# A change to a kernel

A Trainium2 kernel in Tile. Each change is traced through the code before it is run; then its result is given, and at the end why.

## The kernel

This version passes the check below.

~~~python
from contextlib import ExitStack
import concourse.bass as bass
import concourse.tile as tile
from concourse import mybir
from concourse.masks import make_identity
from concourse._compat import with_exitstack
F32 = mybir.dt.float32
AF = mybir.ActivationFunctionType
ALU = mybir.AluOpType
AX = mybir.AxisListType
PSUM = bass.MemoryType.PSUM
P = 128
H = 8
HF = 16
EPS = 1e-5
TINY = 1e-24
class InOrder:
    def __init__(self, tc, engine):
        self._tc, self._engine = tc, engine
    def __getattr__(self, name):
        method = getattr(self._engine, name)
        return lambda *args, **kw: self._tc.keep_in_program_order(method(*args, **kw))
@with_exitstack
def gated_block_kernel(
    ctx: ExitStack,
    tc: tile.TileContext,
    x: bass.AP,
    cx: bass.AP,
    g_xattn: bass.AP,
    g_ffn: bass.AP,
    ln_g: bass.AP,
    ln_b: bass.AP,
    w_in: bass.AP,
    wp_w1: bass.AP,
    wp_b1: bass.AP,
    wp_ln_g: bass.AP,
    wp_ln_b: bass.AP,
    wp_w2: bass.AP,
    wp_b2: bass.AP,
    w_out: bass.AP,
    b_out: bass.AP,
    Wq: bass.AP,
    Wk: bass.AP,
    Wv: bass.AP,
    Wo: bass.AP,
    Wff: bass.AP,
    out: bass.AP,
):
    nc = tc.nc
    B, S, D = x.shape
    M = cx.shape[1]
    NT = S // P
    NTOK = B * S
    NCTX = B * M
    GB = 4
    HD = H * P
    const = ctx.enter_context(tc.tile_pool(name="const", bufs=1))
    pa = ctx.enter_context(tc.tile_pool(name="pa", bufs=2))
    sw = ctx.enter_context(tc.tile_pool(name="sw", bufs=1))
    ps = ctx.enter_context(tc.tile_pool(name="ps", bufs=3, space=PSUM))
    ps_s = ctx.enter_context(tc.tile_pool(name="ps_s", bufs=2, space=PSUM))
    ps_z = ctx.enter_context(tc.tile_pool(name="ps_z", bufs=1, space=PSUM))
    pe, act, dve, pool = (
        InOrder(tc, e) for e in (nc.tensor, nc.scalar, nc.vector, nc.gpsimd)
    )
    x_v = x.rearrange("b (p t) d -> p b t d", t=NT)
    o_v = out.rearrange("b (p t) d -> p b t d", t=NT)
    c_v = cx.rearrange("b m d -> (b m) d")
    ident = const.tile([P, P], F32, name="ident")
    make_identity(nc, ident)
    ones = const.tile([P, P], F32, name="ones")
    dve.memset(ones, 1.0)
    nhalf = const.tile([P, 16], F32, name="nhalf")
    dve.memset(nhalf, -0.5)
    nquart = const.tile([P, H], F32, name="nquart")
    dve.memset(nquart, -0.25)
    phalf = const.tile([H, 1], F32, name="phalf")
    dve.memset(phalf, 0.5)
    gcol = const.tile([P, 2], F32, name="gcol")
    bcol = const.tile([P, 2], F32, name="bcol")
    with nc.allow_non_contiguous_dma(reason="256 values, once"):
        act.dma_start(out=gcol, in_=ln_g.rearrange("(c p) -> p c", p=P))
        act.dma_start(out=bcol, in_=ln_b.rearrange("(c p) -> p c", p=P))
    gates = const.tile([P, 2], F32, name="gates")
    act.dma_start(out=gates[:, 0:1], in_=g_xattn.partition_broadcast(P))
    act.dma_start(out=gates[:, 1:2], in_=g_ffn.partition_broadcast(P))
    winT = const.tile([P, 2, HD], F32, name="winT")
    woutT = const.tile([P, H, D], F32, name="woutT")
    ffw = {}
    for name in ("q", "k", "v"):
        ffw[name] = const.tile([P, 2, D], F32, name=f"w_{name}")
    w_of = const.tile([P, 2, 2 * D], F32, name="w_of")
    kT_all = const.tile([P, 2, NCTX], F32, name="kT_all")
    mv_x = const.tile([P, B * NT, 2], F32, name="mv_x")
    rstd_x = const.tile([P, B * NT], F32, name="rstd_x")
    nmr_x = const.tile([P, B * NT], F32, name="nmr_x")
    aw = const.tile([P, 2, H], F32, name="aw")
    tg = const.tile([P, 2], F32, name="tg")
    def rsqrt_of(r, v):
        rows, n = v.shape
        pool.tensor_tensor(r, v, nhalf[0:rows, 0:n], ALU.pow)
    def rsqrt(src, v, n, tag, rows=P, least=None):
        r = src.tile([rows, n], F32, tag=tag, name=tag)
        if least is None:
            pool.tensor_scalar(r, v, EPS, None, ALU.add)
        else:
            pool.tensor_scalar(r, v, least, None, ALU.max)
        rsqrt_of(r, r)
        return r
    def mm_tile():
        return ps.tile([P, 512], F32, tag="mm", name="mm")
    def head_stats(src, rows, n, tag):
        st = pa.tile([rows, n, 6], F32, tag=f"{tag}st", name=f"{tag}st")
        for i in range(n):
            dve.bn_stats(st[:, i, :], src(i))
        t = pa.tile([rows, 4, n], F32, tag=f"{tag}t", name=f"{tag}t")
        s, d, m2, n2 = (t[:, i, :] for i in range(4))
        dve.tensor_tensor(s, st[:, :, 1], st[:, :, 4], ALU.add)
        dve.tensor_tensor(d, st[:, :, 1], st[:, :, 4], ALU.subtract)
        dve.tensor_tensor(m2, st[:, :, 2], st[:, :, 5], ALU.add)
        dve.scalar_tensor_tensor(d, d, P / 4.0, d, ALU.mult, ALU.mult)
        dve.scalar_tensor_tensor(s, s, P / 4.0, s, ALU.mult, ALU.mult)
        dve.tensor_tensor(m2, m2, d, ALU.add)
        dve.tensor_tensor(n2, m2, s, ALU.add)
        dve.tensor_scalar(d, m2, P - 1.0, None, ALU.add)
        dve.reciprocal(d, d)
        return m2, n2, d
    def transpose_in(src):
        pt = mm_tile()
        for t in range(NT):
            for c in range(2):
                pe.transpose(
                    pt[:, c * S + t * P : c * S + (t + 1) * P],
                    src[:, t, c * P : (c + 1) * P],
                    ident,
                )
        return pt
    fvx = []
    nrx = const.tile([P, 4, 2 * H], F32, name="nrx")
    kept = [{} for _ in range(B)]
    given = set()
    def run(b, stage, *which):
        key = (b, stage.__name__, which)
        if key not in given:
            given.add(key)
            stage(b, *which)
    def load_x(b):
        xt = pa.tile([P, NT, D], F32, tag="x", name="x", bufs=8)
        nc.sync.dma_start(out=xt, in_=x_v[:, b])
        return xt
    def load_queries(b):
        kept[b]["x"] = load_x(b)
    def norm_inputs(b):
        xn = pa.tile([P, NT, D], F32, tag="xn", name="xn", bufs=1)
        for t in range(NT):
            i = b * NT + t
            pool.tensor_scalar(
                xn[:, t, :], kept[b]["x"][:, t, :], mv_x[:, i, 0:1], rstd_x[:, i : i + 1],
                ALU.subtract, ALU.mult,
            )
        kept[b]["xn"] = xn
    def transpose_inputs(b):
        k = kept[b]
        pt = transpose_in(k["xn"])
        xT = pa.tile([P, 2, S], F32, tag="xTc", name="xTc", bufs=1)
        for c in range(2):
            act.activation(
                xT[:, c, :], pt[:, c * S : (c + 1) * S], AF.Identity,
                bias=bcol[:, c : c + 1], scale=gcol[:, c : c + 1],
            )
        k["xTc"] = xT
    def halves_due(b):
        def least(b):
            return 2 * ((min(b, B - 1) * M + M - 1) // P + 1)
        return max(least(b), (least(b) + least(b + 1) + 1) // 2) if b >= 0 else 0
    def key_features(b):
        for half in range(halves_due(b - 1), halves_due(b)):
            i, hh = half // 2, half % 2
            rows = min(P, NCTX - i * P)
            if not fvx:
                for tag in ("wA", "wB"):
                    t = sw.tile([P, 2, HD], F32, tag=tag, name="fvx")
                    fvx.extend(t[:, j, :] for j in range(2))
            fv = fvx[i % 4][0:rows]
            pf = mm_tile()
            for c in range(2):
                pe.matmul(
                    pf[0:rows, :], lhsT=kT_all[:, c, i * P : i * P + rows],
                    rhs=winT[:, c, hh * 512 : (hh + 1) * 512],
                    start=(c == 0), stop=(c == 1),
                )
            act.copy(fv[:, hh * 512 : (hh + 1) * 512], pf[0:rows, :])
    def measure_keys(b):
        for i in range(halves_due(b - 1) // 2, halves_due(b) // 2):
            rows = min(P, NCTX - i * P)
            fv = fvx[i % 4][0:rows]
            nr = nrx[0:rows, i % 4, :]
            m2, n2, rt = head_stats(lambda h: fv[:, h * P : (h + 1) * P], rows, H, "k")
            pool.tensor_tensor(nr[:, 0:H], n2, nquart[0:rows], ALU.pow)
            dve.scalar_tensor_tensor(nr[:, H : 2 * H], m2, P - 1.0, rt, ALU.min, ALU.mult)
    def align_keys(b):
        k = kept[b]
        k["fv"] = sw.tile([P, 4, D], F32, tag="ct", name="fv", bufs=2).rearrange(
            "p a d -> p (a d)"
        )[0:M]
        k["nr"] = pa.tile([M, 2 * H], F32, tag="nr", name="nr")
        at = 0
        while at < M:
            i, row = divmod(b * M + at, P)
            n = min(P - row, M - at)
            nc.sync.dma_start(out=k["fv"][at : at + n], in_=fvx[i % 4][row : row + n])
            nc.sync.dma_start(out=k["nr"][at : at + n], in_=nrx[row : row + n, i % 4, :])
            at += n
    MA = 64
    MR = M - MA
    SL = MA + 32
    def weigh_keys(b):
        k = kept[b]
        k["dk"] = pa.tile([M, H // 2, 2, SL], F32, tag="dk", name="dk", bufs=1)
        pool.tensor_tensor(k["nr"], k["nr"], aw[0:M].rearrange("p w h -> p (w h)"), ALU.mult)
    def scale_keys(b):
        k = kept[b]
        dve.tensor_tensor(
            k["dk"],
            eyes.unsqueeze(1).to_broadcast([M, H // 2, 2, SL]),
            k["nr"][:, 0:H].rearrange("m (g i) -> m g i", i=2).unsqueeze(3).to_broadcast(
                [M, H // 2, 2, SL]
            ),
            ALU.mult,
        )
        for i in range(2):
            dve.tensor_copy(
                k["dk"][:, :, i, M + 16 * i], k["nr"][:, H + i : 2 * H : 2]
            )
    def transpose_keys(b, hh):
        k = kept[b]
        if hh == 0:
            k["fvT"] = pa.tile([P, H, SL], F32, tag="fvT", name="fvT", bufs=2)
        pt = mm_tile()
        for i in range(4):
            h = hh * 4 + i
            pe.matmul(
                pt[:, i * SL : (i + 1) * SL], lhsT=k["fv"][:, h * P : (h + 1) * P],
                rhs=k["dk"][:, h // 2, h % 2, :], start=True, stop=True,
            )
        out = k["fvT"][:, hh * 4 : hh * 4 + 4, :].rearrange("p h m -> p (h m)")
        (act.copy if hh == 0 else dve.tensor_copy)(out, pt[:, 0 : 4 * SL])
    def paired(pt, k, pair, rhs):
        for c in range(2):
            for i in range(2):
                h = 4 * pair + 2 * c + i
                pe.matmul(
                    pt[MA * i : MA * (i + 1), c * S : (c + 1) * S],
                    lhsT=k["fvT"][:, h, 0:MA], rhs=rhs[:, h, :], start=True, stop=True,
                )
    def key_outputs(b, pair):
        k = kept[b]
        if "vw" not in k:
            k["vw"] = pa.tile([P, 5, D], F32, tag="vw", name="vw", bufs=2)
        pg = mm_tile()
        if pair < 2:
            paired(pg, k, pair, woutT)
            out = k["vw"][:, 2 * pair : 2 * pair + 2, :].rearrange("p g c -> p (g c)")
            (act.copy if pair == 0 else dve.tensor_copy)(out, pg)
            return
        for i in (1, 0):
            for j in range(4):
                n = 32 if i else MR + 1
                pe.matmul(
                    pg[32 * j : 32 * j + n, 0:D], lhsT=k["fvT"][:, 2 * j + i, MA : MA + n],
                    rhs=woutT[:, 2 * j + i, :], start=(i == 1), stop=(i == 0),
                )
        dve.tensor_tensor(k["vw"][:, 4, :], pg[:, 0:D], bias_t, ALU.add)
    def query_ratios(b):
        k = kept[b]
        k["s"] = pa.tile([P, 5, S], F32, tag="s", name="s", bufs=1)
        k["pr"] = mm_tile()
        for t in range(NT):
            pe.matmul(
                k["pr"][:, t * P : (t + 1) * P], lhsT=qrps[t].rearrange("p h w -> p (h w)"),
                rhs=ident, start=(t == 0), stop=False,
            )
    def query_scores(b, pair):
        k = kept[b]
        if pair < 2:
            pg = mm_tile()
            paired(pg, k, pair, k["fqT"])
            out = k["s"][:, 2 * pair : 2 * pair + 2, :].rearrange("p g q -> p (g q)")
            (act.copy if pair == 0 else dve.tensor_copy)(out, pg)
            return
        pg = k.pop("pr")
        for i in range(2):
            for j in range(4):
                n = MR + 16 * i
                pe.matmul(
                    pg[32 * j : 32 * j + n, 0:S], lhsT=k["fvT"][:, 2 * j + i, MA : MA + n],
                    rhs=k["fqT"][:, 2 * j + i, :], start=False, stop=(i == 1),
                )
        act.copy(k["s"][:, 4, :], pg[:, 0:S])
    def query_features(b, t, hh):
        k = kept[b]
        if hh == 0:
            k["fq", t] = pa.tile([P, HD], F32, tag="fq", name="fq", bufs=2)
        fq = k["fq", t]
        pf = mm_tile()
        for c in range(2):
            pe.matmul(
                pf, lhsT=k["xTc"][:, c, t * P : (t + 1) * P],
                rhs=winT[:, c, hh * 512 : (hh + 1) * 512],
                start=(c == 0), stop=(c == 1),
            )
        if hh == 0:
            act.copy(fq[:, 0:512], pf)
        else:
            dve.tensor_copy(fq[:, 512:1024], pf)
    def scale_queries(b, t):
        k = kept[b]
        fq = k["fq", t]
        m2, n2, rt = head_stats(lambda h: fq[:, h * P : (h + 1) * P], P, H, "q")
        rq = pa.tile([P, H], F32, tag="rq", name="rq")
        rsqrt_of(rq, n2)
        fq_h = fq.rearrange("p (h d) -> p h d", d=P)
        pool.tensor_tensor(
            fq_h, fq_h, rq.unsqueeze(2).to_broadcast([P, H, P]), ALU.mult
        )
        dve.scalar_tensor_tensor(
            qrps[t][:, :, MR], m2, P - 1.0, rt, ALU.min, ALU.mult
        )
    def transpose_queries(b, t, hh):
        k = kept[b]
        if (t, hh) == (0, 0):
            k["fqT"] = pa.tile([P, H, S], F32, tag="fqT", name="fqT", bufs=1)
        pt = mm_tile()
        for i in range(4):
            h = hh * 4 + i
            pe.transpose(
                pt[:, i * P : (i + 1) * P], k["fq", t][:, h * P : (h + 1) * P], ident
            )
        out = k["fqT"][:, hh * 4 : hh * 4 + 4, t * P : (t + 1) * P]
        src = pt.rearrange("p (h q) -> p h q", q=P)
        (dve.tensor_copy if hh else act.copy)(out, src)
    def attend(b, t):
        k = kept[b]
        po = mm_tile()
        for c in range(5):
            pe.matmul(
                po[:, 0:D], lhsT=k["s"][:, c, t * P : (t + 1) * P], rhs=k["vw"][:, c, :],
                start=(c == 0), stop=(c == 4),
            )
        dve.scalar_tensor_tensor(
            k["x"][:, t, :], po[:, 0:D], tg[:, 0:1], k["x"][:, t, :], ALU.mult, ALU.add
        )
    def ff_stats(b, t):
        k = kept[b]
        st = pa.tile([P, 6], F32, tag="st2", name="st2", bufs=4)
        mv = pa.tile([P, 2], F32, tag="mv2", name="mv2", bufs=4)
        dve.bn_stats(st, k["x"][:, t, :])
        dve.bn_aggr(mv, st)
        k["mv", t] = mv
        k["rs", t] = rsqrt(pa, mv[:, 1:2], 1, "rs2")
    def ff_norm(b, t):
        k = kept[b]
        if t == 0:
            k["xf"] = pa.tile([P, NT, D], F32, tag="xf", name="xf", bufs=1)
        dve.tensor_scalar(
            k["xf"][:, t, :], k["x"][:, t, :], k["mv", t][:, 0:1], k["rs", t][:, 0:1],
            ALU.subtract, ALU.mult,
        )
    def ff_transpose(b):
        k = kept[b]
        pt = transpose_in(k["xf"])
        xT = pa.tile([P, 2, S], F32, tag="xT", name="xT", bufs=1)
        act.copy(xT.rearrange("p c s -> p (c s)"), pt)
        k["xT"] = xT
    def ff_project(b, which):
        k = kept[b]
        xT = k["xT"]
        pp = mm_tile()
        for co in range(2):
            for c in range(2):
                pe.matmul(
                    pp[:, co * S : (co + 1) * S],
                    lhsT=ffw[which][:, c, co * P : (co + 1) * P],
                    rhs=xT[:, c, :],
                    start=(c == 0),
                    stop=(c == 1),
                )
        if which == "k":
            kT = pa.tile([P, 2, S], F32, tag="kTf", name="kTf", bufs=1)
            act.copy(kT.rearrange("p c s -> p (c s)"), pp)
            k["kTf"] = kT
        else:
            q2 = pa.tile([P, 2, 2, S], F32, tag="q2", name="q2", bufs=1)
            for i in range(2):
                act.mul(q2[:, i].rearrange("p c s -> p (c s)"), pp, par16[:, i : i + 1])
            k["q2"] = q2
    def ff_values(b):
        k = kept[b]
        pp = mm_tile()
        for t in range(NT):
            for c in range(2):
                pe.matmul(
                    pp[:, t * D : (t + 1) * D], lhsT=k["xT"][:, c, t * P : (t + 1) * P],
                    rhs=ffw["v"][:, c, :], start=(c == 0), stop=(c == 1),
                )
        v = pa.tile([P, NT, D], F32, tag="v", name="v", bufs=1)
        act.copy(v.rearrange("p t d -> p (t d)"), pp)
        k["v"] = v
    def scores(b, u):
        k = kept[b]
        g, kt = u // 2, u % 2
        sc = [ps_s.tile([P, 2, 2, S], F32, tag="sc", name="sc") for _ in range(2)]
        for j in range(4):
            rows = slice(32 * j, 32 * j + 32)
            pe.matmul(
                sc[j // 2][:, j % 2, :, :],
                lhsT=k["kTf"][rows, g, kt * P : (kt + 1) * P],
                rhs=k["q2"][rows, :, g, :],
                start=True,
                stop=True,
            )
        for jp in range(2):
            nm = pa.tile([P, 2, 2], F32, tag="nm", name="nm", bufs=4)
            dve.tensor_reduce(nm, sc[jp], AX.X, ALU.max, negate=True)
            k["sc", u, jp] = sc[jp], nm
        k["sums", u] = pa.tile([P, 4, 2], F32, tag="sums", name="sums")
    def exponents(b, u, jp):
        k = kept[b]
        sc, nm = k.pop(("sc", u, jp))
        e = pa.tile([P, 2, 2, S], F32, tag="e", name="e", bufs=5)
        for j in range(2):
            for i in range(2):
                act.activation(
                    e[:, j, i, :], sc[:, j, i, :], AF.Exp, bias=nm[:, j, i : i + 1],
                    accum_out=k["sums", u][:, 2 * jp + j, i : i + 1],
                )
        k["e", u, jp] = e
    def scale_values(b, u):
        k = kept[b]
        g, kt = u // 2, u % 2
        sums = k.pop(("sums", u))
        dve.reciprocal(sums, sums)
        dve.tensor_tensor(
            vzs[u % 2][:, :, 0:4:3, :],
            k["v"][:, kt, g * P : (g + 1) * P].rearrange("p (j i d) -> p j i d", i=2, d=16),
            sums.unsqueeze(3).to_broadcast([P, 4, 2, 16]),
            ALU.mult,
        )
    def mix_values(b, u):
        k = kept[b]
        g, kt = u // 2, u % 2
        if u == 0:
            k["zp"] = ps_z.tile([P, 2, S], F32, tag="zp", name="zp")
        es = [k.pop(("e", u, jp)) for jp in range(2)]
        for i in range(2):
            for j in range(4):
                pe.matmul(
                    k["zp"][32 * j : 32 * j + 32, g, :],
                    lhsT=vzs[u % 2][:, j, 2 * i : 2 * i + 2, :].rearrange("p i d -> p (i d)"),
                    rhs=es[j // 2][:, j % 2, i, :],
                    start=(i == 0 and kt == 0),
                    stop=(i == 1 and kt == NT - 1),
                )
        if u == 3:
            zT = pa.tile([P, 2, S], F32, tag="zT", name="zT", bufs=1)
            dve.tensor_copy(zT, k.pop("zp"))
            k["zT"] = zT
    def ff_out(b, t):
        k = kept[b]
        pu = mm_tile()
        for c in range(2):
            pe.matmul(
                pu, lhsT=k["zT"][:, c, t * P : (t + 1) * P], rhs=w_of[:, c, :],
                start=(c == 0), stop=(c == 1),
            )
        if t == 0:
            k["nn"] = pa.tile([P, 2, NT], F32, tag="nn", name="nn")
            k["u"] = pa.tile([P, NT, D], F32, tag="u", name="u")
        ge = pa.tile([P, D], F32, tag="ge", name="ge")
        act.activation(
            ge, pu[:, 0:D], AF.Square, accum_out=k["nn"][:, 0, t : t + 1]
        )
        dve.tensor_copy(k["u"][:, t, :], pu[:, D : 2 * D])
    def ff_norm_first(b):
        k = kept[b]
        k["i1"] = rsqrt(pa, k["nn"][:, 0, :], NT, "i1", least=TINY)
        for t in range(NT):
            ge = pa.tile([P, D], F32, tag="ge", name="ge")
            act.activation(
                ge, k["u"][:, t, :], AF.Square, scale=k["i1"][:, t : t + 1],
                accum_out=k["nn"][:, 1, t : t + 1],
            )
    def ff_norm_second(b):
        k = kept[b]
        i2 = rsqrt(pa, k["nn"][:, 1, :], NT, "i2", least=TINY)
        pool.tensor_tensor(i2, i2, k["i1"], ALU.mult)
        k["i2"] = i2
    def ff_gelu(b):
        k = kept[b]
        u, i2 = k["u"], k["i2"]
        for t in range(NT):
            act.activation(u[:, t, :], u[:, t, :], AF.Gelu, scale=i2[:, t : t + 1])
    def warm_exponentials(b):
        dry = pa.tile([1, 1], F32, tag="dry", name="dry")
        act.activation(dry, ones[0:1, 0:1], AF.Exp)
    def ff_add(b):
        u = kept[b]["u"]
        dve.scalar_tensor_tensor(kept[b]["x"], u, tg[:, 1:2], kept[b]["x"], ALU.mult, ALU.add)
        nc.sync.dma_start(out=o_v[:, b], in_=kept[b]["x"])
        kept[b] = None
    xs = {}
    NG = B // 2
    def load_group(g):
        for b in (2 * g, 2 * g + 1):
            xs[b] = load_x(b)
    w_in_n = sw.tile([P, H, D], F32, tag="wA", name="w_in_n")
    w_out_n = sw.tile([P, 2, HD], F32, tag="wB", name="w_out_n")
    def load_w_in(i):
        nc.sync.dma_start(
            out=w_in_n[:, 4 * i : 4 * i + 4, :],
            in_=w_in.rearrange("(h d) k -> d h k", d=P)[:, 4 * i : 4 * i + 4, :],
        )
    def load_w_out():
        nc.sync.dma_start(out=w_out_n, in_=w_out.rearrange("(c p) e -> p c e", p=P))
    wf_n = sw.tile([P, 2, D], F32, name="wf_n")
    def load_ff(*pairs):
        for w_t, w in pairs:
            nc.sync.dma_start(out=w_t, in_=w.rearrange("(c p) o -> p c o", p=P))
    cts = {}
    def load_ctx(g):
        ct = sw.tile([P, 4, D], F32, tag="ct", name="ct", bufs=2)
        n = min(4, NCTX // P - 4 * g)
        if n > 0:
            nc.sync.dma_start(
                out=ct[:, 0:n, :],
                in_=c_v[4 * g * P : (4 * g + n) * P].rearrange("(t p) d -> p t d", p=P),
            )
        if n < 4:
            nc.sync.dma_start(out=ct[0 : NCTX % P, n, :], in_=c_v[(4 * g + n) * P : NCTX])
        cts[g] = ct
    load_group(0)
    load_group(1)
    load_group(2)
    load_w_in(0)
    load_group(3)
    load_w_in(1)
    load_ctx(0)
    load_w_out()
    load_ctx(1)
    grow = sw.tile([P, D], F32, name="grow")
    nc.sync.dma_start(out=grow, in_=ln_g.partition_broadcast(P))
    w1_n = sw.tile([P, D], F32, name="w1_n")
    nc.sync.dma_start(out=w1_n, in_=wp_w1)
    w2_n = sw.tile([3, P], F32, name="w2_n")
    nc.sync.dma_start(out=w2_n, in_=wp_w2)
    b1_r = sw.tile([1, P], F32, name="b1_r")
    nc.sync.dma_start(out=b1_r, in_=wp_b1.unsqueeze(0))
    b2_r = sw.tile([1, 3], F32, name="b2_r")
    nc.sync.dma_start(out=b2_r, in_=wp_b2.unsqueeze(0))
    bo_n = sw.tile([1, D], F32, name="bo_n")
    nc.sync.dma_start(out=bo_n, in_=b_out.unsqueeze(0))
    wpg = sw.tile([H, P], F32, name="wpg")
    nc.sync.dma_start(out=wpg, in_=wp_ln_g.partition_broadcast(H))
    wpb = sw.tile([H, P], F32, name="wpb")
    nc.sync.dma_start(out=wpb, in_=wp_ln_b.partition_broadcast(H))
    xns = []
    for i in range(5):
        xn = sw.tile([P, D + 1], F32, name=f"xna{i}")
        pool.memset(xn[:, D : D + 1], 1.0)
        xns.append(xn)
    gram = ps_s.tile([P, 2, 2, S], F32, tag="sc", name="sc").rearrange("p c i s -> p c (i s)")
    def x_stats(g):
        for k in range(4 * g, 4 * g + 4):
            st = sw.tile([P, 6], F32, tag="st", name="st", bufs=4)
            dve.bn_stats(st, xs[k // NT][:, k % NT, :])
            dve.bn_aggr(mv_x[:, k, :], st)
    def x_scales(g):
        cols = slice(4 * g, 4 * g + 4)
        r = rstd_x[:, cols]
        pool.tensor_scalar(r, mv_x[:, cols, 1], 1.0 + EPS, EPS * EPS, ALU.mult, ALU.add)
        rsqrt_of(r, r)
        nm = nmr_x[:, cols]
        pool.tensor_scalar(nm, mv_x[:, cols, 0], -1.0, None, ALU.mult)
        pool.tensor_tensor(nm, nm, r, ALU.mult)
    def x_norm(k):
        act.activation(
            xns[k % 5][:, 0:D], xs[k // NT][:, k % NT, :], AF.Identity,
            bias=nmr_x[:, k : k + 1], scale=rstd_x[:, k : k + 1],
        )
    def x_gram(k):
        xn = xns[k % 5]
        for c in range(2):
            pe.matmul(
                gram[:, c, 0 : D + 1 - c * P],
                lhsT=xn[:, c * P : (c + 1) * P],
                rhs=xn[:, c * P : D + 1],
                start=(k == 0),
                stop=(k == B * NT - 1),
            )
    mvs = {}
    ksum = sw.tile([P, 2, 5], F32, name="ksum")
    def ctx_parts(g):
        return [(t, min(P, NCTX - (4 * g + t) * P)) for t in range(4) if (4 * g + t) * P < NCTX]
    def ctx_stats(g):
        ct = cts[g]
        mv = sw.tile([P, 4, 2], F32, tag="mvc", name="mvc", bufs=2)
        r = sw.tile([P, 4], F32, tag="rc", name="rc", bufs=2)
        parts = ctx_parts(g)
        if parts[-1][1] < P:
            dve.memset(mv, 1.0)
        for t, rows in parts:
            st = sw.tile([P, 6], F32, tag="st", name="st", bufs=4)
            dve.bn_stats(st[0:rows], ct[0:rows, t, :])
            dve.bn_aggr(mv[0:rows, t, :], st[0:rows])
        pool.tensor_scalar(r, mv[:, :, 1], EPS, None, ALU.add)
        rsqrt_of(r, r)
        mvs[g] = mv, r
    def ctx_norm(g):
        ct = cts[g]
        mv, r = mvs[g]
        for t, rows in ctx_parts(g):
            (dve if t < 2 else pool).tensor_scalar(
                ct[0:rows, t, :], ct[0:rows, t, :], mv[0:rows, t, 0:1], r[0:rows, t : t + 1],
                ALU.subtract, ALU.mult,
            )
    def ctx_transpose(g, c):
        pt = mm_tile()
        n = 0
        for t, rows in ctx_parts(g):
            pe.transpose(
                pt[:, t * P : t * P + rows], cts[g][0:rows, t, c * P : (c + 1) * P],
                ident[0:rows, 0:rows],
            )
            n += rows
        act.activation(
            kT_all[:, c, 4 * g * P : 4 * g * P + n], pt[:, 0:n], AF.Identity,
            bias=bcol[:, c : c + 1], scale=gcol[:, c : c + 1],
            accum_out=ksum[:, c, g : g + 1],
        )
    def transpose_w_in(c, hh):
        pt = mm_tile()
        for i in range(4):
            pe.transpose(
                pt[:, i * P : (i + 1) * P], w_in_n[:, hh * 4 + i, c * P : (c + 1) * P], ident
            )
        act.copy(winT[:, c, hh * 512 : (hh + 1) * 512], pt)
    def transpose_w_out(hp):
        pt = mm_tile()
        for i in range(4):
            h, c = hp * 2 + i // 2, i % 2
            pe.transpose(
                pt[:, i * P : (i + 1) * P], w_out_n[:, c, h * P : (h + 1) * P], ident
            )
        act.copy(woutT[:, hp * 2 : hp * 2 + 2, :].rearrange("p h c -> p (h c)"), pt)
    w1T = sw.tile([P, 2, P], F32, name="w1T")
    w2T = sw.tile([P, 3], F32, name="w2T")
    def transpose_predictor():
        pt = mm_tile()
        for c in range(2):
            pe.transpose(pt[:, c * P : (c + 1) * P], w1_n[:, c * P : (c + 1) * P], ident)
        pe.transpose(pt[:, 2 * P : 2 * P + 3], w2_n, ident[0:3, 0:3])
        act.copy(w1T.rearrange("p c o -> p (c o)"), pt[:, 0 : 2 * P])
        act.copy(w2T, pt[:, 2 * P : 2 * P + 3])
    woT = sw.tile([P, 2, D], F32, name="woT")
    def transpose_wo():
        pt = mm_tile()
        for c in range(2):
            for co in range(2):
                pe.transpose(
                    pt[:, c * D + co * P : c * D + (co + 1) * P],
                    w_of[:, co, c * P : (c + 1) * P],
                    ident,
                )
        act.copy(woT.rearrange("p c o -> p (c o)"), pt)
    def multiply_wo_wff():
        pt = mm_tile()
        for co in range(2):
            for c in range(2):
                pe.matmul(
                    pt[:, co * D : (co + 1) * D],
                    lhsT=woT[:, c, co * P : (co + 1) * P],
                    rhs=wf_n[:, c, :],
                    start=(c == 0),
                    stop=(c == 1),
                )
        dve.tensor_copy(w_of[:, :, D : 2 * D], pt.rearrange("p (c o) -> p c o", c=2))
    wcs = []
    def centre_w_in(c):
        if c == 0:
            wcs.append(sw.tile([P, 2, HD], F32, tag="wB", name="wc"))
        wm = sw.tile([P, H], F32, tag="wm", name="wm", bufs=2)
        winT_h = winT[:, c, :].rearrange("p (h d) -> p h d", d=P)
        dve.tensor_reduce(wm, winT_h, AX.X, ALU.add)
        dve.tensor_scalar(wm, wm, 1.0 / P, None, ALU.mult)
        pool.tensor_tensor(
            wcs[0][:, c, :].rearrange("p (h d) -> p h d", d=P),
            winT_h,
            wm.unsqueeze(2).to_broadcast([P, H, P]),
            ALU.subtract,
        )
    bias_t = const.tile([P, D], F32, name="bias_t")
    def gate():
        act.activation(tg, gates, AF.Tanh)
    def lay_out_bias():
        pt = mm_tile()
        pe.matmul(pt[0:32, 0:D], lhsT=sel, rhs=bo_n, start=True, stop=True)
        dve.tensor_copy(bias_t[0:32, :], pt[0:32, 0:D])
    par = const.tile([P, 2], F32, name="par")
    par16 = const.tile([P, 2], F32, name="par16")
    qrps, vzs = [], []
    for i in range(2):
        qrps.append(const.tile([P, H, 16], F32, name=f"qrp{i}"))
        vzs.append(const.tile([P, 4, 4, 16], F32, name=f"vz{i}"))
    eyes = const.tile([M, 2, SL], F32, name="eyes")
    offd = sw.tile([P, P], F32, name="offd")
    sel = sw.tile([1, 32], F32, name="sel")
    def set_constants():
        dve.memset(sel, 0.0)
        dve.memset(sel[:, MR + 1 : MR + 2], 1.0)
        pool.memset(par[:, 0:1], 0.0)
        pool.memset(par[:, 1:2], 1.0)
        for j in range(4):
            pool.memset(par[32 * j : 32 * j + 16, 0:1], 1.0)
            pool.memset(par[32 * j : 32 * j + 16, 1:2], 0.0)
        pool.tensor_scalar(par16, par, 1.0 / 16.0, None, ALU.mult)
        for qrp in qrps:
            pool.memset(qrp, 0.0)
            pool.memset(qrp[:, 0, MR + 1 : MR + 2], 1.0)
        pool.memset(bias_t, 0.0)
        pool.memset(eyes, 0.0)
        for i in range(2):
            pool.tensor_copy(eyes[:, i, 0:MA], ident[0:M, 0:MA])
            pool.tensor_copy(
                eyes[:, i, MA + 16 * i : MA + 16 * i + MR], ident[0:M, MA:M]
            )
        for vz in vzs:
            pool.memset(vz, 0.0)
        dve.tensor_scalar(offd, ident, -1.0, 1.0, ALU.mult, ALU.add)
    set_constants()
    between = {
        1: [(transpose_w_in, 0, 0), (transpose_w_in, 1, 0), (load_ff, (w_of[:, :, 0:D], Wo))],
        2: [(ctx_stats, 0), (transpose_w_in, 0, 1), (transpose_w_in, 1, 1)],
        3: [(ctx_norm, 0), (transpose_w_out, 0), (transpose_w_out, 1)],
        4: [(ctx_stats, 1), (transpose_w_out, 2), (transpose_w_out, 3)],
        5: [(ctx_norm, 1), (ctx_transpose, 0, 0), (ctx_transpose, 0, 1), (load_ctx, 2)],
        6: [(centre_w_in, 0), (load_ff, (wf_n, Wff))],
        7: [(ctx_transpose, 1, 0), (ctx_transpose, 1, 1), (load_ctx, 3), (ctx_stats, 2)],
        8: [(ctx_norm, 2), (transpose_wo,)],
        9: [(ctx_stats, 3), (transpose_predictor,)],
        10: [(ctx_norm, 3), (ctx_transpose, 2, 0), (ctx_transpose, 2, 1), (load_ctx, 4)],
        11: [(centre_w_in, 1), (multiply_wo_wff,)],
        12: [
            (ctx_transpose, 3, 0), (ctx_transpose, 3, 1), (ctx_stats, 4),
            (load_ff, *((ffw[n], w) for n, w in zip("qkv", (Wq, Wk, Wv)))),
        ],
        13: [(ctx_norm, 4), (gate,)],
        14: [(ctx_transpose, 4, 0), (ctx_transpose, 4, 1), (lay_out_bias,)],
    }
    for g in range(-2, NG):
        if g + 2 < NG:
            x_stats(g + 2)
            x_scales(g + 2)
        if g == -1:
            for k in range(3):
                x_norm(k)
        if g < 0:
            continue
        extra = between.get(g, [])
        for i in range(4):
            k = 4 * g + i
            if k + 3 < B * NT:
                x_norm(k + 3)
            x_gram(k)
            if i < len(extra):
                stage, *which = extra[i]
                stage(*which)
        if g + 4 < NG:
            load_group(g + 4)
        elif g + 4 < NG + 2:
            for b in (2 * (g + 4 - NG), 2 * (g + 4 - NG) + 1):
                run(b, load_queries)
        if g == NG - 2:
            run(0, norm_inputs)
    wc = wcs[0]
    sums_x = sw.tile([P, 2], F32, name="sums_x")
    for c in range(2):
        dve.tensor_copy(sums_x[:, c : c + 1], gram[:, c, D - c * P : D - c * P + 1])
    lb = sw.tile([P, 2, 2], F32, name="lb")
    gx = sw.tile([P, 2], F32, name="gx")
    dve.tensor_tensor(gx, sums_x, gcol, ALU.mult)
    dve.scalar_tensor_tensor(lb[:, :, 0], bcol, NTOK / 2.0, gx, ALU.mult, ALU.add)
    dve.tensor_copy(lb[:, :, 1], bcol)
    bl = sw.tile([P, 2, 2], F32, name="bl")
    dve.tensor_copy(bl[:, :, 0], bcol)
    dve.tensor_copy(bl[:, :, 1], lb[:, :, 0])
    pt = mm_tile()
    for c in range(2):
        pe.transpose(pt[0:2, c * P : (c + 1) * P], lb[:, c, :], ident)
        pe.transpose(pt[0:2, D + c * P : D + (c + 1) * P], bl[:, c, :], ident)
    lbT = sw.tile([2, 2 * D], F32, name="lbT")
    dve.tensor_copy(lbT, pt[0:2, :])
    gs = sw.tile([P, 2, D], F32, name="gs")
    for c in range(2):
        dve.scalar_tensor_tensor(
            gs[:, c, c * P : D], gram[:, c, 0 : D - c * P], gcol[:, c : c + 1],
            grow[:, c * P : D], ALU.mult, ALU.mult,
        )
    run(0, transpose_inputs)
    run(1, norm_inputs)
    pt = mm_tile()
    for c in range(2):
        pe.matmul(
            pt[:, c * D + c * P : (c + 1) * D], lhsT=lbT[:, c * P : (c + 1) * P],
            rhs=lbT[:, D + c * P : 2 * D], start=True, stop=True,
        )
    for c in range(2):
        dve.tensor_tensor(
            gs[:, c, c * P : D], gs[:, c, c * P : D], pt[:, c * D + c * P : (c + 1) * D], ALU.add
        )
    qk = sw.tile([P, 2, 2], F32, name="qk")
    dve.scalar_tensor_tensor(qk[:, :, 0], gx, 1.0 / NTOK, bcol, ALU.mult, ALU.add)
    dve.tensor_reduce(qk[:, :, 1], ksum, AX.X, ALU.add)
    dve.tensor_scalar(qk[:, :, 1], qk[:, :, 1], 1.0 / NCTX, None, ALU.mult)
    run(0, query_features, 0, 0)
    pt = mm_tile()
    pe.transpose(pt[:, 0:P], gs[:, 0, P:D], ident)
    act.copy(gs[:, 1, 0:P], pt[:, 0:P])
    pt = mm_tile()
    for h in range(H):
        for c in range(2):
            pe.matmul(
                pt[:, 2 * h : 2 * h + 2],
                lhsT=winT[:, c, h * P : (h + 1) * P],
                rhs=qk[:, c, :],
                start=(c == 0),
                stop=(c == 1),
            )
    feat = sw.tile([P, 2, H], F32, name="feat")
    dve.tensor_copy(feat, pt[:, 0 : 2 * H].rearrange("p (h w) -> p w h", w=2))
    y = sw.tile([P, 2, HD], F32, tag="wA", name="y")
    def correlate(co, hh):
        cs = slice(hh * 512, (hh + 1) * 512)
        pt = mm_tile()
        for c in range(2):
            pe.matmul(
                pt, lhsT=gs[:, c, co * P : (co + 1) * P], rhs=wc[:, c, cs],
                start=(c == 0), stop=(c == 1),
            )
        if co == 0:
            dve.tensor_copy(y[:, co, cs], pt)
        else:
            act.copy(y[:, co, cs], pt)
    correlate(0, 0)
    pt = mm_tile()
    for c in range(2):
        pe.matmul(
            pt[0:H, 0:P], lhsT=feat[:, c, :], rhs=w1T[:, c, :], start=(c == 0), stop=False
        )
    pe.matmul(pt[0:H, 0:P], lhsT=ones[0:1, 0:H], rhs=b1_r, start=False, stop=True)
    h1 = sw.tile([H, P], F32, name="h1")
    dve.tensor_copy(h1, pt[0:H, 0:P])
    sth = sw.tile([H, 6], F32, name="sth")
    mvh = sw.tile([H, 2], F32, name="mvh")
    dve.bn_stats(sth, h1)
    dve.bn_aggr(mvh, sth)
    rh = rsqrt(sw, mvh[:, 1:2], 1, "rh", rows=H)
    correlate(1, 0)
    correlate(0, 1)
    dve.tensor_scalar(h1, h1, mvh[:, 0:1], rh[:, 0:1], ALU.subtract, ALU.mult)
    dve.tensor_tensor(h1, h1, wpg, ALU.mult)
    dve.tensor_tensor(h1, h1, wpb, ALU.add)
    dve.tensor_scalar(h1, h1, 0.0, None, ALU.max)
    run(0, query_features, 0, 1)
    correlate(1, 1)
    pt = mm_tile()
    pe.transpose(pt[:, 0:H], h1, ident[0:H, 0:H])
    h1T = sw.tile([P, H], F32, name="h1T")
    dve.tensor_copy(h1T, pt[:, 0:H])
    fcs = sw.tile([P, H], F32, name="fcs")
    def square_up(hh):
        pt = mm_tile()
        for i in range(4):
            hs = slice((hh * 4 + i) * P, (hh * 4 + i + 1) * P)
            for c in range(2):
                pe.matmul(
                    pt[:, i * P : (i + 1) * P], lhsT=wc[:, c, hs], rhs=y[:, c, hs],
                    start=(c == 0), stop=(c == 1),
                )
        fc = sw.tile([P, 4, P], F32, tag="fc", name="fc", bufs=2)
        dve.scalar_tensor_tensor(
            fc,
            pt.rearrange("p (h d) -> p h d", d=P),
            1.0 / NTOK,
            offd.unsqueeze(1).to_broadcast([P, 4, P]),
            ALU.mult,
            ALU.mult,
        )
        for i in range(4):
            act.activation(
                fc[:, i, :], fc[:, i, :], AF.Square,
                accum_out=fcs[:, hh * 4 + i : hh * 4 + i + 1],
            )
    run(0, scale_queries, 0)
    square_up(0)
    run(0, query_features, 1, 0)
    pt = mm_tile()
    pe.matmul(pt[0:H, 0:3], lhsT=h1T, rhs=w2T, start=True, stop=False)
    pe.matmul(pt[0:H, 0:3], lhsT=ones[0:1, 0:H], rhs=b2_r, start=False, stop=True)
    lg = sw.tile([H, 3], F32, name="lg")
    dve.tensor_copy(lg, pt[0:H, 0:3])
    lm = sw.tile([H, 1], F32, name="lm")
    dve.tensor_reduce(lm, lg, AX.X, ALU.max, negate=True)
    square_up(1)
    lsum = sw.tile([H, 1], F32, name="lsum")
    act.activation(lg, lg, AF.Exp, bias=lm, accum_out=lsum)
    dve.reciprocal(lsum, lsum)
    dve.tensor_scalar(lg, lg, lsum[:, 0:1], None, ALU.mult)
    run(0, query_features, 1, 1)
    pt = mm_tile()
    pe.matmul(pt[0:H, 0:1], lhsT=fcs, rhs=ones[:, 0:1], start=True, stop=True)
    ds = sw.tile([H, 1], F32, name="ds")
    dve.tensor_copy(ds, pt[0:H, 0:1])
    pool.tensor_tensor(ds, ds, phalf, ALU.pow)
    act.activation(ds, ds, AF.Exp, scale=-5.0 / (P * P))
    run(0, key_features)
    run(0, measure_keys)
    run(0, align_keys)
    hw = sw.tile([H, 1], F32, name="hw")
    dve.scalar_tensor_tensor(hw, lg[:, 1:2], ds[:, 0:1], lg[:, 0:1], ALU.mult, ALU.add)
    pool.tensor_tensor(hw, hw, phalf, ALU.pow)
    dg = sw.tile([H, 2, H], F32, name="dg")
    dve.tensor_scalar(dg[:, 0, :], ident[0:H, 0:H], hw[:, 0:1], None, ALU.mult)
    dve.tensor_scalar(dg[:, 1, :], ident[0:H, 0:H], lg[:, 2:3], 4.0, ALU.mult, ALU.mult)
    run(0, scale_queries, 1)
    run(0, transpose_queries, 0, 0)
    run(0, transpose_queries, 0, 1)
    pt = mm_tile()
    pe.matmul(
        pt[:, 0 : 2 * H], lhsT=ones[0:H, :], rhs=dg.rearrange("p w h -> p (w h)"),
        start=True, stop=True,
    )
    dve.tensor_copy(aw.rearrange("p w h -> p (w h)"), pt[:, 0 : 2 * H])
    run(0, weigh_keys)
    run(0, scale_keys)
    run(1, transpose_inputs)
    run(1, query_features, 0, 0)
    run(1, query_features, 0, 1)
    run(0, transpose_queries, 1, 0)
    run(0, transpose_queries, 1, 1)
    run(0, transpose_keys, 0)
    run(0, transpose_keys, 1)
    run(1, key_features)
    run(0, query_ratios)
    for pair in range(3):
        run(0, query_scores, pair)
    for pair in range(3):
        run(0, key_outputs, pair)
    run(1, measure_keys)
    run(1, align_keys)
    run(0, attend, 0)
    run(0, ff_stats, 0)
    run(0, ff_norm, 0)
    run(1, query_features, 1, 0)
    run(0, attend, 1)
    run(0, ff_stats, 1)
    run(0, ff_norm, 1)
    run(1, query_features, 1, 1)
    run(1, weigh_keys)
    run(1, scale_keys)
    run(1, scale_queries, 0)
    run(1, scale_queries, 1)
    run(0, ff_transpose)
    run(0, ff_project, "k")
    run(0, ff_project, "q")
    run(0, ff_values)
    cycle = [
        (4, load_queries),
        (-1, mix_values, 3),
        (0, scores, 0),
        (2, transpose_inputs),
        (0, exponents, 0, 0),
        (-1, ff_out, 0),
        (0, exponents, 0, 1),
        (-1, ff_out, 1),
        (1, transpose_queries, 1, 0),
        (1, transpose_queries, 1, 1),
        (2, query_features, 0, 0),
        (1, query_ratios),
        (0, scale_values, 0),
        (-1, ff_norm_first),
        (-1, ff_norm_second),
        (0, scores, 1),
        (1, query_scores, 0),
        (0, exponents, 1, 0),
        (1, query_scores, 1),
        (1, query_scores, 2),
        (0, exponents, 1, 1),
        (0, mix_values, 0),
        (2, measure_keys),
        (2, align_keys),
        (2, query_features, 0, 1),
        (0, scale_values, 1),
        (3, key_features),
        (2, weigh_keys),
        (0, scores, 2),
        (0, exponents, 2, 0),
        (0, mix_values, 1),
        (2, scale_keys),
        (1, attend, 0),
        (1, ff_stats, 0),
        (2, scale_queries, 0),
        (1, attend, 1),
        (0, exponents, 2, 1),
        (-1, ff_gelu),
        (2, warm_exponentials),
        (1, ff_norm, 0),
        (1, ff_stats, 1),
        (0, scale_values, 2),
        (2, query_features, 1, 0),
        (2, query_features, 1, 1),
        (1, ff_norm, 1),
        (3, norm_inputs),
        (2, transpose_keys, 0),
        (2, transpose_keys, 1),
        (0, scores, 3),
        (0, mix_values, 2),
        (2, key_outputs, 2),
        (2, key_outputs, 0),
        (2, key_outputs, 1),
        (1, ff_transpose),
        (2, transpose_queries, 0, 0),
        (0, exponents, 3, 0),
        (2, transpose_queries, 0, 1),
        (2, scale_queries, 1),
        (1, ff_project, "k"),
        (0, exponents, 3, 1),
        (1, ff_project, "q"),
        (1, ff_values),
        (0, scale_values, 3),
        (-1, ff_add),
    ]
    for n in range(-4, B + 1):
        for ahead, stage, *which in cycle:
            if 0 <= n + ahead < B:
                run(n + ahead, stage, *which)
_INS = [
    "x", "ctx_1024", "g_xattn", "g_ffn",
    "L0_xattn_ln_g", "L0_xattn_ln_b", "L0_xattn_w_in",
    "L0_xattn_wp_w1", "L0_xattn_wp_b1", "L0_xattn_wp_ln_g", "L0_xattn_wp_ln_b",
    "L0_xattn_wp_w2", "L0_xattn_wp_b2", "L0_xattn_w_out", "L0_xattn_b_out",
    "L0_ffn_Wq", "L0_ffn_Wk", "L0_ffn_Wv", "L0_ffn_Wo", "L0_ffn_Wff",
]
_OUTS = [((32, 256, 256), "float32")]
def kernel(**inputs):
    import numpy as _np
    import concourse.bacc as _bacc
    import concourse.tile as _tile
    from concourse import mybir as _mybir
    from concourse.bass_utils import run_bass_kernel_spmd as _run
    nc = _bacc.Bacc("TRN2", target_bir_lowering=False, num_devices=1)
    arrays, args = {}, []
    for name in _INS:
        a = _np.ascontiguousarray(inputs[name])
        arrays[f"in_{name}_dram"] = a
        args.append(nc.dram_tensor(f"in_{name}_dram", a.shape, _mybir.dt.from_np(a.dtype), kind="ExternalInput").ap())
    for i, (shape, dtype) in enumerate(_OUTS):
        dt = _mybir.dt.from_np(_np.dtype(dtype))
        args.append(nc.dram_tensor(f"out_{i}_dram", shape, dt, kind="ExternalOutput").ap())
    with _tile.TileContext(nc) as tc:
        gated_block_kernel(tc, *args)
    r = _run(nc, [arrays], core_ids=[0])
    got = tuple(r.results[0][f"out_{i}_dram"] for i in range(len(_OUTS)))
    return got[0]
~~~

## The check

Each version is built for the chip and then run in the instruction-level simulator with its race detector on. The run must end, and the outputs must be finite and agree with the reference within bounds. A version can fail by a data race, a semaphore race, a deadlock, NaN or inf, wrong values, a read of memory that it has not written, or a refusal by the build. The simulator fills memory that was never written with NaN and refuses most reads of bytes that still belong to an earlier tile. Tile gives a tile its slot at its first write; tiles of one tag take their slots in the order in which the code first writes them, while other ready work may be reordered; a deadlock over slots is found when the kernel is built.

## Change 1, to the kernel above

~~~diff
--- before.py
+++ after.py
@@ -151,7 +151,7 @@
     def load_queries(b):
         kept[b]["x"] = load_x(b)
     def norm_inputs(b):
-        xn = pa.tile([P, NT, D], F32, tag="xn", name="xn", bufs=1)
+        xn = sw.tile([P, NT, D], F32, tag="wf_n", name="xn")
         for t in range(NT):
             i = b * NT + t
             pool.tensor_scalar(
@@ -159,16 +159,29 @@
                 ALU.subtract, ALU.mult,
             )
         kept[b]["xn"] = xn
-    def transpose_inputs(b):
-        k = kept[b]
-        pt = transpose_in(k["xn"])
-        xT = pa.tile([P, 2, S], F32, tag="xTc", name="xTc", bufs=1)
+    def move_blocks(out, src, n):
+        for i in range(4):
+            for j in range(4):
+                nc.sync.dma_start(
+                    out=out[32 * j : 32 * j + 32, :, 32 * i : 32 * i + 32],
+                    in_=src[32 * i : 32 * i + 32, :].rearrange("p (n j b) -> p n j b", j=4, b=32)[
+                        :, :, j, :
+                    ],
+                )
+    def turn_inputs(b):
+        k = kept[b]
+        xb = sw.tile([P, NT, D], F32, tag="woT", name="xb")
+        dve.transpose(xb.rearrange("p t d -> p (t d)"), k["xn"].rearrange("p t d -> p (t d)"))
+        k["xTc"] = pa.tile([P, 2, S], F32, tag="xTc", name="xTc", bufs=1)
+        for t in range(NT):
+            move_blocks(k["xTc"][:, :, t * P : (t + 1) * P], xb[:, t, :], 2)
+    def scale_inputs(b):
+        xT = kept[b]["xTc"]
         for c in range(2):
             act.activation(
-                xT[:, c, :], pt[:, c * S : (c + 1) * S], AF.Identity,
+                xT[:, c, :], xT[:, c, :], AF.Identity,
                 bias=bcol[:, c : c + 1], scale=gcol[:, c : c + 1],
             )
-        k["xTc"] = xT
     def halves_due(b):
         def least(b):
             return 2 * ((min(b, B - 1) * M + M - 1) // P + 1)
@@ -326,19 +339,13 @@
         dve.scalar_tensor_tensor(
             qrps[t][:, :, MR], m2, P - 1.0, rt, ALU.min, ALU.mult
         )
-    def transpose_queries(b, t, hh):
-        k = kept[b]
-        if (t, hh) == (0, 0):
+    def turn_queries(b, t):
+        k = kept[b]
+        if t == 0:
             k["fqT"] = pa.tile([P, H, S], F32, tag="fqT", name="fqT", bufs=1)
-        pt = mm_tile()
-        for i in range(4):
-            h = hh * 4 + i
-            pe.transpose(
-                pt[:, i * P : (i + 1) * P], k["fq", t][:, h * P : (h + 1) * P], ident
-            )
-        out = k["fqT"][:, hh * 4 : hh * 4 + 4, t * P : (t + 1) * P]
-        src = pt.rearrange("p (h q) -> p h q", q=P)
-        (dve.tensor_copy if hh else act.copy)(out, src)
+        fb = pa.tile([P, HD], F32, tag="fb", name="fb", bufs=1)
+        dve.transpose(fb, k["fq", t])
+        move_blocks(k["fqT"][:, :, t * P : (t + 1) * P], fb, H)
     def attend(b, t):
         k = kept[b]
         po = mm_tile()
@@ -522,7 +529,7 @@
         )
     def load_w_out():
         nc.sync.dma_start(out=w_out_n, in_=w_out.rearrange("(c p) e -> p c e", p=P))
-    wf_n = sw.tile([P, 2, D], F32, name="wf_n")
+    wf_n = sw.tile([P, 2, D], F32, tag="wf_n", name="wf_n")
     def load_ff(*pairs):
         for w_t, w in pairs:
             nc.sync.dma_start(out=w_t, in_=w.rearrange("(c p) o -> p c o", p=P))
@@ -661,7 +668,7 @@
         pe.transpose(pt[:, 2 * P : 2 * P + 3], w2_n, ident[0:3, 0:3])
         act.copy(w1T.rearrange("p c o -> p (c o)"), pt[:, 0 : 2 * P])
         act.copy(w2T, pt[:, 2 * P : 2 * P + 3])
-    woT = sw.tile([P, 2, D], F32, name="woT")
+    woT = sw.tile([P, 2, D], F32, tag="woT", name="woT")
     def transpose_wo():
         pt = mm_tile()
         for c in range(2):
@@ -781,6 +788,8 @@
                 run(b, load_queries)
         if g == NG - 2:
             run(0, norm_inputs)
+            run(0, turn_inputs)
+            run(0, scale_inputs)
     wc = wcs[0]
     sums_x = sw.tile([P, 2], F32, name="sums_x")
     for c in range(2):
@@ -805,8 +814,9 @@
             gs[:, c, c * P : D], gram[:, c, 0 : D - c * P], gcol[:, c : c + 1],
             grow[:, c * P : D], ALU.mult, ALU.mult,
         )
-    run(0, transpose_inputs)
     run(1, norm_inputs)
+    run(1, turn_inputs)
+    run(1, scale_inputs)
     pt = mm_tile()
     for c in range(2):
         pe.matmul(
@@ -931,9 +941,7 @@
     dg = sw.tile([H, 2, H], F32, name="dg")
     dve.tensor_scalar(dg[:, 0, :], ident[0:H, 0:H], hw[:, 0:1], None, ALU.mult)
     dve.tensor_scalar(dg[:, 1, :], ident[0:H, 0:H], lg[:, 2:3], 4.0, ALU.mult, ALU.mult)
-    run(0, scale_queries, 1)
-    run(0, transpose_queries, 0, 0)
-    run(0, transpose_queries, 0, 1)
+    run(0, turn_queries, 0)
     pt = mm_tile()
     pe.matmul(
         pt[:, 0 : 2 * H], lhsT=ones[0:H, :], rhs=dg.rearrange("p w h -> p (w h)"),
@@ -942,19 +950,18 @@
     dve.tensor_copy(aw.rearrange("p w h -> p (w h)"), pt[:, 0 : 2 * H])
     run(0, weigh_keys)
     run(0, scale_keys)
-    run(1, transpose_inputs)
+    run(0, scale_queries, 1)
     run(1, query_features, 0, 0)
-    run(1, query_features, 0, 1)
-    run(0, transpose_queries, 1, 0)
-    run(0, transpose_queries, 1, 1)
     run(0, transpose_keys, 0)
     run(0, transpose_keys, 1)
+    run(1, query_features, 0, 1)
+    for pair in (2, 0, 1):
+        run(0, key_outputs, pair)
     run(1, key_features)
+    run(0, turn_queries, 1)
     run(0, query_ratios)
     for pair in range(3):
         run(0, query_scores, pair)
-    for pair in range(3):
-        run(0, key_outputs, pair)
     run(1, measure_keys)
     run(1, align_keys)
     run(0, attend, 0)
@@ -977,14 +984,13 @@
         (4, load_queries),
         (-1, mix_values, 3),
         (0, scores, 0),
-        (2, transpose_inputs),
+        (1, turn_queries, 1),
         (0, exponents, 0, 0),
         (-1, ff_out, 0),
+        (-1, ff_out, 1),
         (0, exponents, 0, 1),
-        (-1, ff_out, 1),
-        (1, transpose_queries, 1, 0),
-        (1, transpose_queries, 1, 1),
         (2, query_features, 0, 0),
+        (2, query_features, 0, 1),
         (1, query_ratios),
         (0, scale_values, 0),
         (-1, ff_norm_first),
@@ -996,19 +1002,20 @@
         (1, query_scores, 2),
         (0, exponents, 1, 1),
         (0, mix_values, 0),
+        (2, scale_queries, 0),
+        (2, query_features, 1, 0),
+        (2, query_features, 1, 1),
+        (0, scale_values, 1),
         (2, measure_keys),
         (2, align_keys),
-        (2, query_features, 0, 1),
-        (0, scale_values, 1),
-        (3, key_features),
+        (3, norm_inputs),
         (2, weigh_keys),
         (0, scores, 2),
         (0, exponents, 2, 0),
         (0, mix_values, 1),
-        (2, scale_keys),
         (1, attend, 0),
         (1, ff_stats, 0),
-        (2, scale_queries, 0),
+        (2, scale_keys),
         (1, attend, 1),
         (0, exponents, 2, 1),
         (-1, ff_gelu),
@@ -1016,10 +1023,9 @@
         (1, ff_norm, 0),
         (1, ff_stats, 1),
         (0, scale_values, 2),
-        (2, query_features, 1, 0),
-        (2, query_features, 1, 1),
+        (3, key_features),
         (1, ff_norm, 1),
-        (3, norm_inputs),
+        (2, scale_queries, 1),
         (2, transpose_keys, 0),
         (2, transpose_keys, 1),
         (0, scores, 3),
@@ -1027,17 +1033,17 @@
         (2, key_outputs, 2),
         (2, key_outputs, 0),
         (2, key_outputs, 1),
+        (2, turn_queries, 0),
+        (3, turn_inputs),
         (1, ff_transpose),
-        (2, transpose_queries, 0, 0),
         (0, exponents, 3, 0),
-        (2, transpose_queries, 0, 1),
-        (2, scale_queries, 1),
         (1, ff_project, "k"),
         (0, exponents, 3, 1),
         (1, ff_project, "q"),
         (1, ff_values),
         (0, scale_values, 3),
         (-1, ff_add),
+        (3, scale_inputs),
     ]
     for n in range(-4, B + 1):
         for ahead, stage, *which in cycle:
~~~

### Trace

1. The hunks, in order.
 - `norm_inputs`: `xn` moves from `pa` to `sw`, tag "wf_n", one slot.
 - `transpose_inputs` becomes three pieces. `move_blocks` issues 16 DMAs. `turn_inputs` does a VectorE transpose into `xb` (tag "woT") and then DMAs into `xTc`. `scale_inputs` is a ScalarE affine in place on `xTc`. `xTc` keeps `bufs=1`.
 - `turn_queries` replaces `transpose_queries`: a new `pa` tile `fb` (`bufs=1`), then DMAs into `fqT`.
 - `wf_n` and `woT` get explicit tags.
 - Prologue: batch 0 is turned and scaled at `g == NG - 2`; batch 1 is normed, turned and scaled where `run(0, transpose_inputs)` stood.
 - Later prologue: `scale_queries` 1, the query turns and the `key_outputs` order move.
 - `cycle`: `turn_inputs` and `scale_inputs` run 3 ahead near the end of a trip; query stages for batch n+2 are regrouped.

2. Block arithmetic. The Trainium skill (VectorE page) says the VectorE transpose works on independent 32×32 blocks, each left in its place. So `xb[32i+a, t, 128n+32j+b] = xn[32i+b, t, 128n+32j+a]`. The DMA for (i, j) writes `out[32j+a, n, 32i+b]` from that element, giving feature 128n+32j+a at token 32i+b. For i=0, j=0 this is the diagonal block; for i=1, j=2 partitions 32..63 feed partitions 64..95; for i=3, j=3 both sides are 96..127. All 16 blocks together cover 128 partitions × n × 128 columns. With n=2 this is `xTc`, with n=8 `fqT[h]`. Partitions stay in dim 0 and the last dim is a 32-element run. The argument `n` is unused and harmless; the layout closes correctly.

3. Operands of the new instructions. The VectorE transposes are fp32, SBUF to SBUF, both dims multiples of 32 ([128, 512] and [128, 1024]). The DMAs touch SBUF only. `act.activation(xT[:, c, :], xT[:, c, :], ...)` has identical input and output ranges, per element. No illegal operand is seen.

4. Does the added 4096-byte `fb` overflow SBUF? `pa` loses `xn` (2048 bytes), so net growth is 2048. `MR + 2 <= 16` in `qrp[:, 0, MR + 1 : MR + 2]` bounds M at 78; take M=77, NCTX=2464, with tiles rounded to 32 bytes.
 - `const`: the tiles before `winT` 1248, `winT`/`woutT` 16384, `ffw` 6144, `w_of` 4096, `kT_all` 19712, `mv_x`/`rstd_x`/`nmr_x` 1024, `aw`/`tg`/`nrx` 352, `bias_t` 1024, `par`s 64, `qrp` 1024, `vz` 2048, `eyes` 768: 53888.
 - `pa`: stats 1280, `x` 16384, `xTc` 2048, `nr` 128, `dk` 3072, `fvT` 6144, `vw` 10240, `s` 5120, `fq` 8192, `rq` 64, `fqT` 8192, `fb` 4096, `st2`/`mv2`/`rs2` 320, `xf`/`xT`/`kTf` 6144, `q2` 4096, `v` 2048, `nm`/`sums` 192, `e` 20480, `zT` 2048, `nn` 64, `u` 4096, `ge` 2048, `i1`/`i2`/`dry` 192: 106688.
 - `sw`: `wA`/`wB` 16384, `wf_n` 2048, `ct` 8192, the small weights through `wpb` 5152, `xna` 5280, statistics 320, `w1T`/`w2T`/`woT` 3104, `wm` through `bl` 832, `lbT`/`gs` 4096, `qk` through `fcs` 768, `fc` 4096, the rest 224: 50496.
 - The sum is 211072 bytes against about 208 KiB (the SBUF page). It fits by about 1,700; M=78 adds only 256.

5. Shared tags "wf_n" and "woT". `wf_n` is loaded at g=6 and `woT` written at g=8. Both are last read by `multiply_wo_wff` at g=11. `xn` of batch 0 and `xb` of batch 0 are first written later, at g=14. In `turn_inputs` `xn` is read by one transpose and `xb` by the DMAs, so both free without waiting on queries. These two chains close.

6. Batch 0 at g=14. `kept[0]["x"]` is loaded at g=12 (`g + 4 < NG + 2`, with b = 0, 1). `xTc` of batch 0 is the first tile of its tag, written by 32 DMAs and scaled on ScalarE. Nothing it needs comes later; this closes.

7. Batch 1 in the prologue. Is the single `xTc` slot free when `run(1, turn_inputs)` needs it? The last readers of batch 0's tile are `lhsT=k["xTc"][:, c, t * P : (t + 1) * P]` in `query_features`. The four calls `run(0, query_features, 0, 0)`, `0, 1`, `1, 0` and `1, 1` all stand after `run(1, scale_inputs)`. In the passing code `run(1, transpose_inputs)` came after all four. Now batch 1's DMAs are the first write of a second `xTc`, and with `bufs=1` they wait for the release of the first, hence for `run(0, query_features, 1, 1)` on TensorE.

8. Could the scheduler let those later matmuls run first? The sync queue is not wrapped in `InOrder`, and TensorE does not wait directly for the DMAs. ScalarE, however, is wrapped: `scale_inputs(1)` issues `act.activation(xT[:, c, :], xT[:, c, :], ...)`, which needs batch 1's DMAs, and every later `act` instruction keeps its place behind it.

9. How far TensorE gets with ScalarE stopped there. The `lbT` product is evacuated by VectorE. `run(0, query_features, 0, 0)` fills an "mm" slot whose reader is `act.copy(fq[:, 0:512], pf)`, behind the blocked activation. Next `pe.transpose(pt[:, 0:P], gs[:, 0, P:D], ident)` fills a slot whose reader is `act.copy(gs[:, 1, 0:P], pt[:, 0:P])`, also blocked. The `feat` product uses the third slot and VectorE frees it. Then `correlate(0, 0)` with c=1 reads `gs[:, 1, 0:P]`, which that blocked copy writes. TensorE is also in program order and stops here, well before `run(0, query_features, 1, 1)`.

10. The cycle is therefore closed: ScalarE's `scale_inputs(1)` waits for the DMAs into `xTc` of batch 1; these wait for the release of batch 0's `xTc`; that waits for later TensorE reads; TensorE waits for a ScalarE copy behind `scale_inputs(1)`. No choice of ready work breaks it, because both engines are pinned and the tag has one slot.

11. Remaining places. In the steady cycle `(3, turn_inputs)` follows all four `query_features` of batch n+2, so the same slot is free there. `turn_queries(b, 1)` fills the rest of `fqT` in the next trip before `query_scores`, and `fb` is freed by its DMAs. In the prologue `key_outputs` now follows `transpose_keys`, which supplies `fvT`. No earlier failure appears.

12. Weighing: layout, space and the two shared weight tags close. The one fault is the prologue order of `run(1, turn_inputs)` and `run(1, scale_inputs)` ahead of batch 0's query reads with `xTc` at one slot. It holds on every schedule and would be met while the kernel is built. The forecast is a slot deadlock.

Verdict before the run: it deadlocks (chance of passing: 3 in 100).

### Result

The version deadlocked.

~~~text
DeadlockException: Deadlock detected!
Tile x_3402 (needed by I-3403, InstDMACopy from kernel.py::149) is waiting for a slot of tag 'x' (without tag= or offset=, a tile's tag is its name) of pool 'pa' (bufs=8); all of that tag's slots are held by x_1651, x_2051, x_2509, x_2967, x_878, x_880, x_915, x_917.
Tile xTc_1021 (needed by I-1022, InstDMACopy from kernel.py::165) is waiting for a slot of tag 'xTc' (without tag= or offset=, a tile's tag is its name) of pool 'pa' (bufs=1); all of that tag's slots are held by xTc_951.
If the tiles on a line above must be live at the same time, raise bufs= for their tag or give some of them another tag.
  line 1075, in kernel: with _tile.TileContext(nc) as tc:
~~~

## Trying a fix

Steps 7 to 10 found this fault. In the message's second tile line, xTc_1021, written by the DMA of line 165, waits for xTc_951 at bufs=1: batch 1 behind batch 0. The repair must put the turn and scale of batch 1 after all four batch 0 query reads.

~~~diff
--- before.py
+++ after.py
@@ -816,6 +816,4 @@
         )
     run(1, norm_inputs)
-    run(1, turn_inputs)
-    run(1, scale_inputs)
     pt = mm_tile()
     for c in range(2):
@@ -951,4 +949,6 @@
     run(0, weigh_keys)
     run(0, scale_keys)
+    run(1, turn_inputs)
+    run(1, scale_inputs)
     run(0, scale_queries, 1)
     run(1, query_features, 0, 0)
~~~

Batch 0's last read of `xTc` now precedes batch 1's DMAs and the ScalarE activation, so the slot frees without later work. The `xn` of batch 1 stays in "wf_n" longer, but batch 2 is normed only in the cycle. The `x` line should go too, since its slots wait on stalled batches. The space total is unchanged. The remaining risk is a fault in the new DMA turns, hidden until now; order and layout look sound, so passing is likely. Chance of passing: 84 in 100.

The patched version passed the check.

The run confirms that the slot order closes and that the new turns give right values in the simulator; the patched version was not run on a chip. The patch cures the fault. It gives up only the early place of batch 1's turn and scale in the prologue. The try's "must" is too strong for the turn. Its DMAs are not wrapped in `InOrder`, and by steps 8 to 10 the cycle closes through `scale_inputs(1)` on ScalarE; moving the scale alone was not tried. `run(1, turn_inputs)` could stand earlier, directly after `run(0, query_features, 1, 1)`, with `run(1, scale_inputs)` where it is now; that placement was not tried here.

## Why change 1 failed

The deciding rule comes from the message: a tile waits until a slot of its tag is released. The code adds `keep_in_program_order`, so waiting work on ScalarE or TensorE cannot be overtaken by later work on the same engine. Before the change, `run(1, transpose_inputs)` stood after all four batch 0 query reads, so each reader of the old tile was already issued.

On a chip. The build stops while the instructions are being ordered, so no program exists and nothing reaches a chip.

The trace in hindsight. The forecast was right, and steps 7 to 10 decided it; they hold.

Step 5 is false where it says "so both free without waiting on queries". `xb` is freed by the DMAs into `xTc`, and for batch 1 these wait for batch 0's query reads; only `xn` frees after the transpose.

Step 4's sums recount to 53888, 106688, 50496 and 211072 bytes. M=77 there is an assumption, since M is not printed. Step 8 relies on `keep_in_program_order`, whose body is left out. The first run settles the deadlock; the pass of the patched version settles, in the simulator, the block layout of step 2 and, by its build, the doubt over space. The runs showed no second fault.

To carry over. When the first write of a tile is moved earlier in a program-ordered kernel, find the tile whose slot it takes. Check that every use of that tile is issued before the write, or that those uses do not themselves wait for the new tile and need no engine that its program order holds behind the new write or behind work that waits for it.
